# A change to a kernel

A Trainium2 kernel in Tile for eight cores. Each change is traced through the code before it is run; then its result is given, and at the end why.

## The inputs

From the reference program:

~~~python
kernel_name = 'mk_vit_tower_d1_tok_img768_r4_f9647e'
~~~

The reference program's inputs, by name, type and shape, before any split over the cores:

~~~text
x: bfloat16 [16, 3, 96, 96]
L0_tok_conv_w: bfloat16 [192, 3, 16, 16]
L0_tok_conv_b: bfloat16 [192]
L0_tok_pos_table: bfloat16 [1024, 192]
L0_attn_norm1_w: bfloat16 [192]
L0_attn_in_proj_W: bfloat16 [192, 1025]
L0_attn_conv_w: bfloat16 [640, 4]
L0_attn_conv_b: bfloat16 [640]
L0_attn_dt_bias: bfloat16 [1]
L0_attn_A_log: bfloat16 [1]
L0_attn_D: bfloat16 [1]
L0_attn_ssm_norm_w: bfloat16 [384]
L0_attn_out_proj_W: bfloat16 [384, 192]
L0_attn_norm2_w: bfloat16 [192]
L0_attn_mlp_W1: bfloat16 [192, 768]
L0_attn_mlp_W2: bfloat16 [768, 192]
L0_ffn_Wg: bfloat16 [192, 8]
L0_ffn_W1: bfloat16 [8, 192, 384]
L0_ffn_b1: bfloat16 [8, 384]
L0_ffn_W2: bfloat16 [8, 384, 192]
L0_ffn_b2: bfloat16 [8, 192]
~~~

## The kernel

This version passes the check below.

~~~python
import numpy as np
import concourse.bass as bass
from concourse import mybir
BF = mybir.dt.bfloat16
F32 = mybir.dt.float32
AF = mybir.ActivationFunctionType
OP = mybir.AluOpType
ET = mybir.EngineType
U = 76
G1 = 40
EPS = 1e-5
def input_shard_spec():
    return {"x": (("core_a", "core_b", "hbm"), None, None, None)}
def _consts():
    repa = np.zeros((128, U), np.float32)
    repb = np.zeros((128, U), np.float32)
    eq = np.zeros((128, U), np.float32)
    for im in range(2):
        o = im * G1
        for a in range(36):
            ph, pw = a // 6, a % 6
            (repb if pw >= 3 else repa)[(36 if ph >= 3 else 0) + a, o + a] = 1.0
            repa[72, o + a] = 1.0
            eq[o + a, o + a] = 1.0
    return np.concatenate([repa, repb, eq], axis=1)
def kernel(tc, ins, outs):
    nc = tc.nc
    V, S, P, PE, Y = nc.vector, nc.scalar, nc.gpsimd, nc.tensor, nc.sync
    import ml_dtypes
    cst_d = nc.inline_tensor(_consts().astype(ml_dtypes.bfloat16), name="cst_tab")
    NC = 3 * U
    with tc.sbuf_pool(name="sb", bufs=1) as sb, tc.psum_pool(name="ps", bufs=1) as ps, \
            tc.manual_schedule(engines={ET.PE, ET.Activation, ET.SP, ET.DVE, ET.Pool}):
        def st(shape, dt=BF, name=None):
            return sb.tile(shape, dt, name=name)
        def pt(shape, tag, dt=F32):
            return ps.tile(shape, dt, name=tag, tag=tag)
        def im2(ap):
            return ap.rearrange("p ... (b l) -> p ... b l", b=2)
        S.preload_act_table_set("softplus")
        cst = st([128, NC], name="cst")
        xs = st([112, 16 * U], name="xs")
        cw = st([96, 2, 768], name="cw")
        posb = st([73, 384], name="posb")
        wi = st([96, 2, 1025], name="wi")
        wd = st([96, 2], name="wd")
        cwk = st([128, 5, 4], name="cwk")
        cb = st([1, 640], name="cb")
        sc = st([U, 3], name="sc")
        n1 = st([96, 2], name="n1")
        n2 = st([96, 2], name="n2")
        nw = st([128, 3], name="nw")
        wo = st([128, 3, 192], name="wo")
        w1 = st([96, 2, 768], name="w1")
        w2 = st([128, 6, 192], name="w2")
        wg = st([96, 2, 8], name="wg")
        ew1 = st([97, 8, 2, 384], name="ew1")
        ew2 = st([128, 8, 3, 192], name="ew2")
        eb2 = st([8, 192], name="eb2")
        z0 = st([128, 512], name="z0")
        ones = st([128, 128], name="ones")
        V.memset(z0[:], 0.0)
        V.memset(ones[:], 1.0)
        V.memset(xs[0:32, 576:16 * G1], 0.0)
        V.memset(xs[32:64, :], 0.0)
        x = ins["x"]
        cwd = ins["L0_tok_conv_w"][:, :, :, :].rearrange("(a p) c i j -> p a (c i j)", p=96)
        pos = ins["L0_tok_pos_table"][:, :]
        def loadx(q, c, b):
            q.dma_start(out=xs[c * 16:(c + 1) * 16, b * 16 * G1:b * 16 * G1 + 576].rearrange("p (h w) -> p h w", h=6),
                        in_=x[b, c, :, :].rearrange("(ph i) w -> i ph w", i=16))
        Y.dma_start(out=cw[:, 0, :], in_=cwd[:, 0, :])
        Y.dma_start(out=cw[:, 1, :], in_=cwd[:, 1, :])
        for c in (1, 2):
            for b in range(2):
                loadx(Y, c, b)
        Y.dma_start(out=posb[72:73, 0:192], in_=ins["L0_tok_conv_b"][:].unsqueeze(0))
        Y.dma_start(out=cst[:], in_=cst_d[:, :])
        Y.dma_start(out=wd[:], in_=ins["L0_attn_in_proj_W"][:, 1024:1025].rearrange("(p c) n -> p (c n)", c=2))
        Y.dma_start(out=n1[:], in_=ins["L0_attn_norm1_w"][:].rearrange("(p c) -> p c", c=2))
        Y.dma_start(out=sc[:, 0:1], in_=ins["L0_attn_A_log"][:].unsqueeze(0).to_broadcast([U, 1]))
        Y.dma_start(out=sc[:, 2:3], in_=ins["L0_attn_dt_bias"][:].unsqueeze(0).to_broadcast([U, 1]))
        Y.dma_start(out=wi[:], in_=ins["L0_attn_in_proj_W"][:, :].rearrange("(p c) n -> p c n", c=2))
        Y.dma_start(out=cb[:], in_=ins["L0_attn_conv_b"][:].unsqueeze(0))
        Y.dma_start(out=sc[:, 1:2], in_=ins["L0_attn_D"][:].unsqueeze(0).to_broadcast([U, 1]))
        Y.dma_start(out=wo[:], in_=ins["L0_attn_out_proj_W"][:, :].rearrange("(c p) n -> p c n", c=3))
        Y.dma_start(out=nw[:], in_=ins["L0_attn_ssm_norm_w"][:].rearrange("(c p) -> p c", c=3))
        Y.dma_start(out=n2[:], in_=ins["L0_attn_norm2_w"][:].rearrange("(p c) -> p c", c=2))
        Y.dma_start(out=w1[:], in_=ins["L0_attn_mlp_W1"][:, :].rearrange("(p c) n -> p c n", c=2))
        Y.dma_start(out=w2[:], in_=ins["L0_attn_mlp_W2"][:, :].rearrange("(p c) n -> p c n", c=6))
        Y.dma_start(out=wg[:], in_=ins["L0_ffn_Wg"][:, :].rearrange("(p c) n -> p c n", c=2))
        Y.dma_start(out=eb2[:], in_=ins["L0_ffn_b2"][:, :])
        Y.dma_start(out=ew1[96:97, :, 0, :], in_=ins["L0_ffn_b1"][:, :].unsqueeze(0))
        for h in range(2):
            es = slice(4 * h, 4 * h + 4)
            Y.dma_start(out=ew1[0:96, es, :, :], in_=ins["L0_ffn_W1"][es, :, :].rearrange("e (p c) n -> p e c n", c=2))
        for h in range(2):
            es = slice(4 * h, 4 * h + 4)
            Y.dma_start(out=ew2[:, es, :, :], in_=ins["L0_ffn_W2"][es, :, :].rearrange("e (p c) n -> p e c n", c=3))
        loadx(P, 0, 0)
        loadx(P, 0, 1)
        ident = st([128, 128], name="ident")
        P.affine_select(ident[:], ones[:], [[-1, 128]], OP.is_equal, 0.0, base=0, channel_multiplier=1)
        idU = ident[0:U, 0:U]
        P.dma_start(out=cwk[:], in_=ins["L0_attn_conv_w"][:, :].rearrange("(q p) k -> p q k", p=128))
        for o in range(2):
            P.dma_start(out=posb[36 * o:36 * o + 36, :],
                        in_=bass.AP(pos.tensor, o * 32 * 192, [[160 * 192, 6], [5 * 192, 6], [1, 384]]))
        repA = cst[0:73, 0:U]
        repB = cst[0:72, U:2 * U]
        eq = cst[0:U, 2 * U:3 * U]
        bW = pt([128, 512], "bW")
        def warm(n, cols=128):
            for _ in range(n):
                PE.matmul(bW[:, 0:cols], z0[:, 0:128], z0[:, 0:cols], start=True, stop=True, skip_group_check=True)
        mh = st([U, 1], F32, name="mh")
        V.memset(mh[:], -0.5)
        ee = st([U, 1], F32, name="ee")
        V.memset(ee[:], float(np.e))
        onf = st([U, U], F32, name="onf")
        V.memset(onf[:], 1.0)
        xr = st([128, 5, U + 3], name="xr")
        V.memset(xr[:, :, 0:3], 0.0)
        hg = st([128, 8, 3, U], name="hg")
        V.memset(hg[:, :, :, 36:G1], 0.0)
        xF = st([97, 2, U], name="xF")
        V.memset(xF[96:97, :, :], 1.0)
        def pow_rs(a, name):
            r = st([U, 1], F32, name=name)
            P.tensor_tensor(r[:], a, mh[:], OP.pow)
            return r
        def rstd(v, name, scale=1.0, add=EPS):
            a = st([U, 1], F32, name=name + "a")
            V.tensor_scalar(a[:], v, scale, add, OP.mult, OP.add)
            return pow_rs(a[:], name)
        dg = st([128, 5, 4, 128], name="dg")
        cwf = st([128, 5, 4], F32, name="cwf")
        def mkdg(eng, q, ks=range(4)):
            for k in ks:
                if eng is S:
                    S.activation(dg[:, q, k, :], ident[:], AF.Copy, scale=cwf[:, q, k:k + 1])
                else:
                    V.tensor_scalar(dg[:, q, k, :], ident[:], cwk[:, q, k:k + 1], None, OP.mult)
        pws = [pt([128, 8, 96], f"b{h}", BF) for h in range(3)]
        for h in range(3):
            PE.matmul(pws[h][:].rearrange("p j o -> p (j o)").bitcast(F32), z0[:, 0:128], z0[:, 0:384], start=True, stop=True)
        warm(2, 512)
        warm(1)
        wT = st([112, 8, 192], name="wT")
        for a in range(2):
            for j in range(8):
                for u in range(2):
                    bank = pws[0] if a == 0 else pws[1 + j // 4]
                    PE.transpose(bank[u * 64:u * 64 + 48, j, :], cw[:, a, u * 8 + j:768:16], ident[0:96, 0:96])
        warm(5)
        V.tensor_copy(wT[:, :, 0:96], pws[0][0:112, :, :])
        V.tensor_copy(xs[64:112, 0:16 * U - 8], xs[0:48, 8:16 * U])
        V.tensor_copy(cwf[:], cwk[:])
        mkdg(V, 3)
        mkdg(V, 4)
        mkdg(V, 1, range(2))
        S.copy(wT[:, 0:4, 96:192], pws[1][0:112, 0:4, :])
        S.copy(wT[:, 4:8, 96:192], pws[2][0:112, 4:8, :])
        mkdg(S, 0)
        scf = st([U, 3], F32, name="scf")
        wdn = st([96, 2], F32, name="wdn")
        P.tensor_tensor(wdn[:], wd[:], n1[:], OP.mult)
        P.tensor_copy(scf[:, 0:1], sc[:, 0:1])
        aexp = st([U, 1], F32, name="aexp")
        P.tensor_tensor(aexp[:], ee[:], scf[:, 0:1], OP.pow)
        dwd = st([96, 2, 96], name="dwd")
        pwB = pt([U, 2, 96], "b3")
        wB = st([U, 192], name="wB")
        H = pt([U, 192], "bH")
        for i, j in enumerate((0, 1, 2, 3, 4, 5, 6, 7)):
            PE.matmul(H[:], xs[:, j:16 * U:16], wT[:, j, :], start=(i == 0), stop=False)
        PE.matmul(H[:], repB, posb[0:72, 192:384], start=False, stop=False)
        PE.matmul(H[:], repA, posb[0:73, 0:192], start=False, stop=True)
        for c in range(2):
            S.activation(dwd[:, c, :], ident[0:96, 0:96], AF.Copy, scale=wdn[:, c:c + 1])
        warm(6)
        for c in range(2):
            PE.matmul(pwB[:, c, :], ones[0:96, 0:U], dwd[:, c, :], start=True, stop=True)
        mkdg(S, 1, range(2, 3))
        S.copy(wB[:].rearrange("t (p c) -> t c p", c=2), pwB[:])
        mkdg(S, 1, range(3, 4))
        mkdg(S, 2, range(1))
        warm(14)
        st1 = st([U, 6], F32, name="st1")
        mv1 = st([U, 2], F32, name="mv1")
        V.bn_stats(st1[:], H[:])
        V.bn_aggr(mv1[:], st1[:])
        r2 = rstd(mv1[:, 1:2], "r2", 1.0 + EPS, EPS * EPS)
        d2 = st([U, U], name="d2")
        P.tensor_scalar(d2[:], idU, r2[:, 0:1], 1.0, OP.mult, OP.mult)
        hc = st([U, 192], name="hc")
        V.tensor_scalar(hc[:], H[:], mv1[:, 0:1], None, OP.subtract)
        junk0 = st([U, 192], name="junk0")
        sdt = st([U, 1], F32, name="sdt")
        V.scalar_tensor_tensor(junk0[:], H[:], mv1[:, 0:1], wB[:], OP.subtract, OP.mult, accum_out=sdt[:])
        V.tensor_copy(scf[:, 2:3], sc[:, 2:3])
        pT = pt([96, 2, U], "b0")
        hcv = hc[:].rearrange("t (p c) -> t c p", c=2)
        for c in range(2):
            PE.matmul(pT[:, c, :], hcv[:, c, :], idU, start=True, stop=True)
        hF = st([96, 2, U], name="hF")
        warm(6)
        V.tensor_tensor(hF[:], pT[:], n1[:].unsqueeze(2).to_broadcast([96, 2, U]), OP.mult)
        dtc = st([U, 1], F32, name="dtc")
        S.activation(dtc[:], sdt[:], AF.Softplus, scale=r2[:, 0:1], bias=scf[:, 2:3])
        S.preload_act_table_set("silu_and_others")
        pr = pt([128, 5, U], "b2")
        pR2 = pt([128, U], "b1")
        PE.matmul(pR2[:], ones[0:U, 0:128], d2[:], start=True, stop=True)
        for q in (3, 4):
            for c in range(2):
                PE.matmul(pr[:, q, :], wi[:, c, 384 + q * 128:512 + q * 128], hF[:, c, :], start=(c == 0), stop=(c == 1))
        for q in (0, 1, 2):
            for c in range(2):
                PE.matmul(pr[:, q, :], wi[:, c, 384 + q * 128:512 + q * 128], hF[:, c, :], start=(c == 0), stop=(c == 1))
        pBC = pt([128, 2, U], "b4")
        for q in range(2):
            PE.matmul(pBC[:, q, :], cb[0:1, 384 + q * 128:512 + q * 128], ones[0:1, 0:U], start=(q == 0), stop=False, skip_group_check=True)
        pX = pt([U, 384], "b5")
        PE.matmul(pX[:], ones[0:1, 0:U], cb[0:1, 0:384], start=True, stop=False, skip_group_check=True)
        r2B = st([128, U], F32, name="r2B")
        V.tensor_copy(r2B[:], pR2[:])
        for k in (1, 2):
            P.tensor_scalar(dg[:, 2, k, :], ident[:], cwf[:, 2, k:k + 1], 1.0, OP.mult, OP.mult)
        eA = st([U, 1], F32, name="eA")
        av = st([U, 1], F32, name="av")
        V.tensor_scalar(eA[:], dtc[:], aexp[:, 0:1], -1.0, OP.mult, OP.mult)
        P.tensor_tensor(av[:], ee[:], eA[:], OP.pow)
        def rb(n):
            return r2B[:].unsqueeze(1).to_broadcast([128, n, U])
        V.tensor_tensor(xr[:, 3:5, 3:], pr[:, 3:5, :], rb(2), OP.mult)
        V.tensor_tensor(xr[:, 0:3, 3:], pr[:, 0:3, :], rb(3), OP.mult)
        mkdg(V, 2, range(3, 4))
        pz = pt([128, 3, U], "b3")
        for c3 in range(2):
            for c in range(2):
                PE.matmul(pz[:, c3, :], wi[:, c, c3 * 128:c3 * 128 + 128], hF[:, c, :], start=(c == 0), stop=(c == 1))
        for q in range(2):
            for k in range(4):
                PE.matmul(pBC[:, q, :], dg[:, 3 + q, k, :], xr[:, 3 + q, k:k + U], start=False, stop=(q == 1 and k == 3), skip_group_check=True)
        for c in range(2):
            PE.matmul(pz[:, 2, :], wi[:, c, 256:384], hF[:, c, :], start=(c == 0), stop=(c == 1))
        dav = st([U, U], F32, name="dav")
        V.tensor_scalar(dav[:], eq, av[:, 0:1], None, OP.mult)
        ddt = st([U, U], F32, name="ddt")
        V.tensor_scalar(ddt[:], eq, dtc[:, 0:1], None, OP.mult)
        P.tensor_copy(scf[:, 1:2], sc[:, 1:2])
        dI = st([U, U], name="dI")
        P.tensor_scalar(dI[:], eq, scf[:, 1:2], 1.0, OP.mult, OP.mult)
        sB = st([128, 2, U], name="sB")
        S.activation(sB[:], pBC[:], AF.Silu)
        paB = pt([U, U], "b0")
        for q in range(3):
            if q == 2:
                PE.matmul(paB[:], onf[:], dav[:], start=True, stop=True)
            for k in range(4):
                PE.matmul(pX[:, q * 128:(q + 1) * 128], xr[:, q, k:k + U], dg[:, q, k, :], start=False, stop=(k == 3), skip_group_check=True)
        zt = st([128, 3, U], name="zt")
        V.tensor_tensor(zt[:], pz[:], rb(3), OP.mult)
        Q = st([U, U], F32, name="Q")
        V.tensor_tensor_scan(Q[:], paB[:], ddt[:], 0.0, OP.mult, OP.add)
        pG = pt([U, U], "b4")
        PE.matmul(pG[:], sB[:, 0, :], sB[:, 1, :], start=True, stop=True)
        M = st([U, U], name="M")
        V.tensor_tensor(M[:], pG[:], Q[:], OP.mult)
        py = pt([128, 3, U], "b2")
        sX = st([U, 384], name="sX")
        sZ = st([128, 3, U], name="sZ")
        for c in range(3):
            if c == 2:
                S.activation(sZ[:], zt[:], AF.Silu)
            S.activation(sX[:, c * 128:c * 128 + 128], pX[:, c * 128:c * 128 + 128], AF.Silu)
        S.preload_act_table_set("gelu_and_others")
        warm(4)
        for c in range(3):
            PE.matmul(py[:, c, :], sX[:, c * 128:c * 128 + 128], dI[:], start=True, stop=False)
            PE.matmul(py[:, c, :], sX[:, c * 128:c * 128 + 128], M[:], start=False, stop=True)
        warm(5)
        g = st([128, 3, U], name="g")
        V.tensor_tensor(g[:], py[:], sZ[:], OP.mult)
        sq = st([128, 3, U], name="sq")
        V.tensor_tensor(sq[:], g[:], g[:], OP.mult)
        nwf = st([128, 3], F32, name="nwf")
        P.tensor_copy(nwf[:], nw[:])
        wop = st([128, 3, 192], name="wop")
        for c in range(3):
            P.tensor_scalar(wop[:, c, :], wo[:, c, :], nwf[:, c:c + 1], 1.0, OP.mult, OP.mult)
        a1 = st([U, 1], F32, name="a1")
        P.tensor_scalar(a1[:], mv1[:, 1:2], 1.0, EPS, OP.mult, OP.add)
        r1 = pow_rs(a1[:], "r1")
        suu = st([U, 1], F32, name="suu")
        P.tensor_scalar(suu[:], mv1[:, 1:2], r1[:, 0:1], r1[:, 0:1], OP.mult, OP.mult)
        suu2 = st([U, 1], F32, name="suu2")
        P.tensor_scalar(suu2[:], suu[:], 1.0, EPS, OP.mult, OP.add)
        idf = st([U, U], F32, name="idf")
        P.tensor_copy(idf[:], idU)
        iot = st([U, 8], F32, name="iot")
        P.iota(iot[:], [[1, 8]], base=0, channel_multiplier=0, allow_small_or_imprecise_dtypes=True)
        u = st([U, 192], name="u")
        V.tensor_scalar(u[:], hc[:], r1[:, 0:1], None, OP.mult)
        pmo = pt([U, 192], "b3")
        for c in range(3):
            PE.matmul(pmo[:], g[:, c, :], wop[:, c, :], start=(c == 0), stop=(c == 2))
        pss = pt([U, 1], "b1")
        for c in range(3):
            PE.matmul(pss[:], sq[:, c, :], ones[:, 0:1], start=(c == 0), stop=(c == 2))
        wgs = pt([96, 8], "b0")
        for c in range(2):
            PE.matmul(wgs[:], ones[0:96, 0:96], wg[:, c, :], start=(c == 0), stop=(c == 1))
        warm(12)
        a3 = st([U, 1], F32, name="a3")
        V.tensor_scalar(a3[:], pss[:], 1.0 / 384, EPS, OP.mult, OP.add)
        r3 = pow_rs(a3[:], "r3")
        mo = st([U, 192], name="mo")
        S.copy(mo[:], pmo[:])
        junk = st([U, 192], name="junk")
        smm = st([U, 1], F32, name="smm")
        S.activation(junk[:], pmo[:], AF.Square, scale=float(192 ** -0.5), accum_out=smm[:])
        junk2 = st([U, 192], name="junk2")
        sum_ = st([U, 1], F32, name="sum_")
        V.scalar_tensor_tensor(junk2[:], mo[:], 2.0 / 192, u[:], OP.mult, OP.mult, accum_out=sum_[:])
        d3 = st([U, U], name="d3")
        V.tensor_scalar(d3[:], idU, r3[:, 0:1], None, OP.mult)
        t1 = st([U, 1], F32, name="t1")
        V.tensor_scalar(t1[:], smm[:], r3[:, 0:1], sum_[:, 0:1], OP.mult, OP.add)
        a4 = st([U, 1], F32, name="a4")
        V.tensor_scalar(a4[:], t1[:], r3[:, 0:1], suu2[:, 0:1], OP.mult, OP.add)
        r4 = pow_rs(a4[:], "r4")
        pR = pt([96, 2, U], "b4")
        uv = u[:].rearrange("t (p c) -> t c p", c=2)
        mov = mo[:].rearrange("t (p c) -> t c p", c=2)
        for c in range(2):
            PE.matmul(pR[:, c, :], uv[:, c, :], idU, start=True, stop=False)
            PE.matmul(pR[:, c, :], mov[:, c, :], d3[:], start=False, stop=True)
        rF = st([96, 2, U], name="rF")
        V.tensor_tensor(rF[:], pR[:], n2[:].unsqueeze(2).to_broadcast([96, 2, U]), OP.mult)
        wgc = st([96, 2, 8], F32, name="wgc")
        for c in range(2):
            V.scalar_tensor_tensor(wgc[:, c, :], wgs[:], -1.0 / 192, wg[:, c, :], OP.mult, OP.add)
        d4 = st([U, U], name="d4")
        V.tensor_scalar(d4[:], idU, r4[:, 0:1], None, OP.mult)
        gm = st([128, 6, U], name="gm")
        pms = []
        for h in range(2):
            pm = pt([128, 3, U], f"b{5 - 5 * h}")
            pass
            pms.append(pm)
            for k in range(3):
                c6 = 3 * h + k
                for c in range(2):
                    PE.matmul(pm[:, k, :], w1[:, c, c6:768:6], rF[:, c, :], start=(c == 0), stop=(c == 1))
        pR4 = pt([128, U], "b2")
        PE.matmul(pR4[:], ones[0:U, 0:128], d4[:], start=True, stop=True)
        pmc = st([128, 6, U], name="pmc")
        for h in range(2):
            S.copy(pmc[:, 3 * h:3 * h + 3, :], pms[h][:])
        pmr = st([128, 6, U], name="pmr")
        for h in range(2):
            V.tensor_tensor(pmr[:, 3 * h:3 * h + 3, :], pmc[:, 3 * h:3 * h + 3, :], pR4[:].unsqueeze(1).to_broadcast([128, 3, U]), OP.mult)
            S.activation(gm[:, 3 * h:3 * h + 3, :], pmr[:, 3 * h:3 * h + 3, :], AF.Gelu)
        warm(8)
        for c6 in range(6):
            PE.matmul(H[:], gm[:, c6, :], w2[:, c6, :], start=False, stop=(c6 == 5), skip_group_check=True)
        st2 = st([U, 6], F32, name="st2")
        mv2 = st([U, 2], F32, name="mv2")
        half = st([8, 8, 128], name="half")
        P.memset(half[:], 0.5)
        sel = st([8, 8, 128], name="sel")
        P.affine_select(sel[:], half[:], [[-1, 8], [0, 128]], OP.is_equal, 0.0, base=0, channel_multiplier=1)
        eb2h = st([8, 192], name="eb2h")
        P.tensor_scalar(eb2h[:], eb2[:], 0.5, 1.0, OP.mult, OP.mult)
        V.bn_stats(st2[:], H[:])
        V.bn_aggr(mv2[:], st2[:])
        r5 = rstd(mv2[:, 1:2], "r5")
        h32 = st([U, 192], F32, name="h32")
        S.copy(h32[:], H[:])
        ph32 = pt([96, 2, U], "b2")
        h32v = h32[:].rearrange("t (p c) -> t c p", c=2)
        warm(8)
        for c in range(2):
            PE.transpose(ph32[:, c, :], h32v[:, c, :], idf[:])
        hT = st([96, 2, U], F32, name="hT")
        S.copy(hT[:], ph32[:])
        hc2 = st([U, 192], name="hc2")
        V.tensor_scalar(hc2[:], h32[:], mv2[:, 0:1], None, OP.subtract)
        pg = pt([U, 8], "b3")
        d5 = st([U, U], name="d5")
        V.tensor_scalar(d5[:], idU, r5[:, 0:1], None, OP.mult)
        warm(8)
        pL = pt([96, 2, U], "b4")
        hc2v = hc2[:].rearrange("t (p c) -> t c p", c=2)
        for c in range(2):
            PE.matmul(pL[:, c, :], hc2v[:, c, :], d5[:], start=True, stop=True)
        for c in range(2):
            PE.matmul(pg[:], hT[:, c, :], wgc[:, c, :], start=(c == 0), stop=(c == 1))
        warm(3)
        m8 = st([U, 8], F32, name="m8")
        V.tensor_copy(xF[0:96, :, :], pL[:])
        V.max(m8[:], pg[:])
        i8 = st([U, 8], mybir.dt.uint32, name="i8")
        dm = st([U, 1], F32, name="dm")
        V.tensor_scalar(dm[:], m8[:, 1:2], m8[:, 0:1], 0.5, OP.subtract, OP.mult)
        V.max_index(i8[:], m8[:], pg[:])
        e1 = st([U, 8], F32, name="e1")
        V.tensor_scalar(e1[:], iot[:], i8[:, 0:1], None, OP.is_equal)
        msk = st([U, 8], F32, name="msk")
        V.scalar_tensor_tensor(msk[:], iot[:], i8[:, 1:2], e1[:], OP.is_equal, OP.add)
        dif = st([U, 8], F32, name="dif")
        V.scalar_tensor_tensor(dif[:], iot[:], i8[:, 1:2], e1[:], OP.is_equal, OP.subtract)
        thg = st([U, 1], F32, name="thg")
        S.activation(thg[:], dm[:], AF.Tanh, scale=r5[:, 0:1])
        gw = st([U, 8], name="gw")
        V.scalar_tensor_tensor(gw[:], dif[:], thg[:, 0:1], msk[:], OP.mult, OP.add)
        he = st([128, 8, 3, 2, 36], name="he")
        gT = st([8, U], name="gT")
        def real(ap):
            return bass.AP(ap.tensor, ap.offset, [*ap.ap[:-1], [G1, 2], [1, 36]])
        def up(q):
            ph = pt([128, 2, 3, 72], ("b5", "b0", "b1", "bW")[q])
            for e2_ in range(2):
                e = 2 * q + e2_
                for c3 in range(3):
                    PE.matmul(ph[:, e2_, c3, :], ew1[0:97, e, 0, c3:384:3], real(xF[0:97, 0, :]), start=True, stop=False)
                    PE.matmul(ph[:, e2_, c3, :], ew1[0:96, e, 1, c3:384:3], real(xF[0:96, 1, :]), start=False, stop=True)
            S.activation(he[:, 2 * q:2 * q + 2, :, :, :], ph[:].rearrange("p e c (b l) -> p e c b l", b=2), AF.Gelu)
        pBs = []
        for q in range(3):
            up(q)
        pgT = pt([8, U], "b3", BF)
        PE.transpose(pgT[:], gw[:], idU)
        V.tensor_copy(gT[:], pgT[:])
        up(3)
        for h in range(2):
            pB = pt([128, 4, 2, 36], ("b2", "b4")[h])
            pBs.append(pB)
            for e in range(4):
                PE.matmul(pB[:, e, :, :], sel[:, 4 * h + e, :], real(gT[:, :]), start=True, stop=True)
        PE.matmul(H[:], gT[:], eb2h[:], start=False, stop=False, skip_group_check=True)
        for e in range(8):
            V.tensor_tensor(real(hg[:, e, :, :]), he[:, e, :, :, :], pBs[e // 4][:, e % 4, :, :].unsqueeze(1).to_broadcast([128, 3, 2, 36]), OP.mult)
            for c3 in range(3):
                PE.matmul(H[:], hg[:, e, c3, :], ew2[:, e, c3, :], start=False, stop=(e == 7 and c3 == 2), skip_group_check=True)
        mine = st([U, 192], name="mine")
        V.tensor_copy(mine[:], H[:])
        every = st([U // 2, 8, 384], name="every")
        with tc.collective(replica_groups=[list(range(8))], shared_outs=[every[:]], sems=1) as cc:
            (recv,) = cc.sems
            cc.remote_dma_broadcast_einops(every[:], mine[:], remote_sem=recv, repeat="R (q two) f -> S q R (two f)", sizes={"two": 2})
            cc.wait_inc(recv, 16, acquire=[every[:]])
        for b, q in ((0, Y), (1, Y)):
            q.dma_start(out=outs[0][b:16:2, :, :].rearrange("r (q two) d -> q r (two d)", two=2),
                        in_=every[G1 // 2 * b:G1 // 2 * b + 18, :, :])
~~~

## The check

Each version is built for the chip and then run in the instruction-level simulator with its race detector on. The run must end, and the outputs must be finite and agree with the reference within bounds. A version can fail by a data race, a semaphore race, a deadlock, NaN or inf, wrong values, a read of memory that it has not written, or a refusal by the build. The simulator fills memory that was never written with NaN and refuses most reads of bytes that still belong to an earlier tile. Tile gives a tile its slot at its first write; tiles of one tag take their slots in the order in which the code first writes them, while other ready work may be reordered; a deadlock over slots is found when the kernel is built. The race detector takes semaphore waits and drains, with what follows from them, as order. Queue order serves between TensorE's matmuls and transposes, except in the row-tile case below; on another engine it does not order a compute instruction's write after an earlier compute instruction's read, whatever the distance. It also counts as data races, when nothing orders them, two engines on one PSUM bank and 32-partition quadrant, reads included; two matmuls from different row tiles of one tiling mode into one bank and quadrant; and two Pool instructions in which different Q7 cores both read or both write the same 16 partitions, the cores being counted from each operand's start partition. A wait on an engine's compute instruction covers its earlier compute instructions. Most reads of SBUF or PSUM bytes last written under another tensor's name are refused, padding included.

## Change 1, to the kernel above

~~~diff
--- before.py
+++ after.py
@@ -447,11 +447,24 @@
                 PE.matmul(H[:], hg[:, e, c3, :], ew2[:, e, c3, :], start=False, stop=(e == 7 and c3 == 2), skip_group_check=True)
         mine = st([U, 192], name="mine")
         V.tensor_copy(mine[:], H[:])
-        every = st([U // 2, 8, 384], name="every")
-        with tc.collective(replica_groups=[list(range(8))], shared_outs=[every[:]], sems=1) as cc:
+        every = nc.dram_tensor("every", (16, 36, 192), BF, kind="Internal")
+        from concourse.kernels.custom_comms.operand import get_peer_info
+        from concourse.libnrt import ArmIdentity
+        place = {}
+        for k in range(128):
+            arm = ArmIdentity(k, n=128)
+            place[arm.logical] = arm.pa
+        with tc.collective(replica_groups=[list(range(8))], shared_outs=[every[:, :, :]], sems=1) as cc:
             (recv,) = cc.sems
-            cc.remote_dma_broadcast_einops(every[:], mine[:], remote_sem=recv, repeat="R (q two) f -> S q R (two f)", sizes={"two": 2})
-            cc.wait_inc(recv, 16, acquire=[every[:]])
-        for b, q in ((0, Y), (1, Y)):
-            q.dma_start(out=outs[0][b:16:2, :, :].rearrange("r (q two) d -> q r (two d)", two=2),
-                        in_=every[G1 // 2 * b:G1 // 2 * b + 18, :, :])
+            for arm in tc.SwitchCoreId([ET.Pool, ET.SP], n=128):
+                r = arm.logical % 8
+                base = arm.logical - r
+                dst = place[base]
+                peer = get_peer_info(arm.pa, dst)
+                for b in range(2):
+                    cc.remote_dma(every[2 * r + b, :, :], mine[G1 * b:G1 * b + 36, :], remote_sem=recv,
+                                  pid=dst.pnc, routing_id=dst.rid, dma_engine_mask=peer.peer_dma_mask)
+                if r == 0:
+                    total = sum(2 * bin(get_peer_info(place[base + q], dst).peer_dma_mask).count("1") for q in range(8))
+                    cc.wait_inc(recv, total, acquire=[every[:, :, :]])
+                    Y.dma_start(out=outs[0][:, :, :].rearrange("b l d -> (b l d)"), in_=every[:, :, :].rearrange("b l d -> (b l d)"))
~~~

### Trace

1. The diff has one hunk, at the tail of the kernel, and it has these parts.
 - `every` changes from an SBUF tile [38, 8, 384] to an Internal DRAM tensor (16, 36, 192) in BF.
 - A table `place` is built from 128 `ArmIdentity` objects.
 - The collective keeps `sems=1` and one group of eight, and its `shared_outs` becomes the DRAM tensor.
 - `remote_dma_broadcast_einops` becomes two `remote_dma` calls per core, inside a `SwitchCoreId` over Pool and SP.
 - `wait_inc(recv, 16)` becomes `wait_inc(recv, total)`, only where `r == 0`.
 - The two output DMAs on Y become one, also only where `r == 0`.
 - No PSUM bank, PSUM tag or matmul changes.

2. Space. The SBUF tile `every` took 8 * 384 * 2 = 6144 bytes per partition and is gone. Nothing is added in SBUF. The DRAM tensor is 16 * 36 * 192 * 2 = 221184 bytes. SBUF use shrinks, so space closes.

3. Source shapes. `mine` is [76, 192], and `mine[G1 * b:G1 * b + 36, :]` gives rows 0..35 for b = 0 and rows 40..75 for b = 1. Both are inside 76 rows. The destination `every[2 * r + b, :, :]` is [36, 192], so the shapes match. Rows 36..39, the padding between the images, are no longer sent. `V.tensor_copy(mine[:], H[:])` writes all 76 rows first.

4. Row order, traced by core. Rank 0 fills rows 0 and 1, rank 3 fills rows 6 and 7, and rank 7 fills rows 14 and 15. The old output took `outs[0][b:16:2]` with r running over the eight senders, so image b of rank r went to row 2r + b. That is the same mapping. The old `(two f)` packing put tokens 2q and 2q+1 side by side and the output DMA undid it; the new layout is already token by feature. The final flat copy moves 110592 elements in the same order on both sides. Do the values land in the right places? Yes, all sixteen rows are covered exactly once.

5. Dtype. The old output DMA went from a BF tile to `outs[0]` on Y. The Trainium skill's DMA page says that a cast needs the GpSimd path, so `outs[0]` must be BF for the old kernel to work on Y. The new `every` is BF as well, so the single DMA on Y still does no cast.

6. Identity arithmetic. For logical 0, r = 0 and base = 0. For logical 5, r = 5 and base = 0, so `dst = place[0]`. For logical 127, r = 7 and base = 120. `place` has an entry for every logical index before the switch starts, provided that logical indices cover 0..127, so `place[base + q]` with base + 7 at most 127 finds its key. The `dst.pnc` and `dst.rid` used are fields of the same kind of object that `get_peer_info` receives.

7. Semaphore count. In the old form, eight senders together gave 16, hence two increments from each. In the new form every sender issues two DMAs, each on the engines of `peer.peer_dma_mask`. If each engine in the mask posts one increment, a sender contributes 2 * popcount(mask). `total` sums exactly that for q = 0..7, with the arguments in the same order as the send: source place, then `dst`. The sender's own contribution at q = 0 is included, and rank 0 does send to itself in its arm. So the sum covers each issued DMA once. The builder lines that fix the increment per engine are left out; the author's formula agrees with the Trainium skill's account of each participating engine posting a +1 after its data.

8. Can the wait pass early? The Trainium skill's DMA page warns that two DMAs sharing one semaphore can fill each other's counts at an intermediate value. Here the wait is for the full sum over all sixteen DMAs, not for a part of it. No increment beyond the sum exists, so the full value means that every DMA has landed. Question closed by `total` and by the single wait.

9. Seven ranks have no wait on `recv`. Does anything increment it there? Every `remote_dma` names `pid=dst.pnc`, the root, so their `recv` stays at 0 and nothing is left waiting. They still send, and the root's wait depends only on sends that do not wait for it. No cycle is formed.

10. Ordering of `mine`. The Vector copy writes `mine`, and the remote DMA reads it as an ordinary tracked operand, so the dependency is recorded at the call. Nothing writes `mine` later. `every` on the root is read by Y after `wait_inc(..., acquire=[every[:, :, :]])`, which covers the whole DRAM range, and the switch holds both Pool and SP. The read is ordered after all eight senders.

11. The output itself. Previously each core wrote its whole `outs[0]`; now only rank 0 does. Would the other seven copies be compared? `input_shard_spec` shards only `x`, and no printed line says which core's output is taken. If every copy were compared, seven would hold memory that was never written, which reads as NaN. The check's output line is left out. The change builds the whole exchange around one root, which fits an output that is taken from the first core.

12. Other legality. A DRAM destination for a remote DMA is admitted by the Trainium skill's hang page, which counts a remote DMA into HBM among remote writes. No DMA transpose is issued in this kernel, so its hang condition about transposes with remote writes does not arise. The flat copy is contiguous and small, far from the descriptor limit.

13. Weighing. No race, count mismatch or wrong index appears in the printed lines. The riskiest new access is the Y read of the remotely written `every`; `cc.wait_inc(recv, total, acquire=[every[:, :, :]])` closes it. The remaining doubt is the seven unwritten outputs, which would show as NaN if compared. The forecast is a narrow pass.

Verdict before the run: it passes the check (chance of passing: 54 in 100).

### Result

The version passed the check.

## Why change 1 passed

A near version produced NaN or inf:

~~~text
concourse.bass_interp.WorkerFailure: Worker process crashed during simulation: 2 (exit code 1), 6 (exit code 1), 8 (exit code 1)
Worker 2 raised bass_rust.NonfiniteError: every has 110592 nan elements, 100%
(The other workers' errors are in this exception's `raised`, and on stderr.)
~~~

From that version to this one:

~~~diff
--- before.py
+++ after.py
@@ -457,5 +457,5 @@
         with tc.collective(replica_groups=[list(range(8))], shared_outs=[every[:, :, :]], sems=1) as cc:
             (recv,) = cc.sems
-            for arm in tc.SwitchCoreId([ET.Pool], n=128):
+            for arm in tc.SwitchCoreId([ET.Pool, ET.SP], n=128):
                 r = arm.logical % 8
                 base = arm.logical - r
@@ -468,3 +468,3 @@
                     total = sum(2 * bin(get_peer_info(place[base + q], dst).peer_dma_mask).count("1") for q in range(8))
                     cc.wait_inc(recv, total, acquire=[every[:, :, :]])
-        Y.dma_start(out=outs[0][:, :, :].rearrange("b l d -> (b l d)"), in_=every[:, :, :].rearrange("b l d -> (b l d)"))
+                    Y.dma_start(out=outs[0][:, :, :].rearrange("b l d -> (b l d)"), in_=every[:, :, :].rearrange("b l d -> (b l d)"))
~~~

The place where it could most easily have broken is the read of `every` on a core other than the root. Every `remote_dma` names `pid=dst.pnc` with `dst = place[base]`, so on the other seven cores `every` is never written. The simulator fills such memory with NaN.

The near version shows this. Its `Y.dma_start` stood after the switch, so every core ran it. A dependent after the join waits for the largest count over the arms, and the join pads the other arms up to it. A non-root core therefore passed its wait and read its own unwritten tensor: "every has 110592 nan elements, 100%", which is 16 * 36 * 192, the whole tensor. The message names workers 2, 6 and 8; that they are non-root cores is likely.

The passing version puts the `Y.dma_start` under `if r == 0:` and adds `ET.SP` to `SwitchCoreId`, since Y is the SP queue. Only the root reads. `wait_inc` executes nothing; the DMA waits because it reads the buffer in `acquire=`, for that arm's `total`, which counts both DMAs of all eight senders.

The rule that decides, that unwritten memory is NaN and a read of it fails, comes from the check and the message. No skill page is needed.

On a chip. No chip run of this version is shown, and a pass in the simulator leaves that open.

The trace in hindsight. Step 10 comes closest, with the wait and the switch over both Pool and SP, but no step asks what the DMA would read on a non-root core; step 13 credits only `wait_inc`, while the `if r == 0` guard is equally needed. Step 9 is false in "their `recv` stays at 0": the join pads the other arms up to the largest announced count. Its "Seven ranks have no wait on `recv`" is false too: every announced count is waited for at the end of the kernel, and on those ranks the padding meets that wait. The recounted numbers, 221184 bytes, 110592 elements and rows 2r + b, hold. Step 6 assumed indices cover 0..127, step 7 the increment per engine, and step 11 which output is taken. The pass settles step 11's doubt: seven unwritten outputs did not fail the check.

To carry over. When an all-core exchange becomes a gather to one core, check that each later read of the gathered buffer runs only on the core that was written, with its issuing engine in the switch, since a padded count lets other cores through.
